# A change to a kernel

A Trainium2 kernel in Tile. Each change is traced through the code before it is run; then its result is given, and at the end why.

## The inputs

From the reference program:

~~~python
kernel_name = 'mk_conv_preact_d4_conv_nchw192_6d5073'
~~~

The reference program's inputs, by name, type and shape:

~~~text
x: float32 [2, 192, 96, 96]
L0_conv_w_reduce: float32 [180, 192]
L0_conv_b_reduce: float32 [180]
L0_conv_w_offset: float32 [360, 180]
L0_conv_b_offset: float32 [360]
L0_conv_w_dcnw: float32 [180, 180, 3, 3]
L0_conv_b_dcnw: float32 [180]
L0_conv_w_dcnh: float32 [180, 180, 3, 3]
L0_conv_b_dcnh: float32 [180]
L0_conv_w_expand: float32 [192, 180]
L0_conv_b_expand: float32 [192]
L0_conv_w_attn: float32 [2, 180]
L0_conv_b_attn: float32 [2]
L1_conv_merge_w: float32 [192, 192, 1, 1]
L1_conv_merge_b: float32 [192]
L2_conv_Wk: float32 [192, 192]
L2_conv_Wv: float32 [192, 192]
L2_conv_Wr: float32 [192, 192]
L2_conv_Wo: float32 [192, 192]
L2_conv_ln_g: float32 [192]
L2_conv_ln_b: float32 [192]
L2_conv_w_decay: float32 [192]
L2_conv_u: float32 [192]
L3_conv_W_in: float32 [768, 192]
L3_conv_conv_w: float32 [384, 1, 4]
L3_conv_conv_b: float32 [384]
L3_conv_W_x: float32 [44, 384]
L3_conv_W_dt: float32 [384, 12]
L3_conv_b_dt: float32 [384]
L3_conv_A_log: float32 [384, 16]
L3_conv_D: float32 [384]
L3_conv_W_out: float32 [192, 384]
~~~

## The kernel

This version passes the check below. Parts that the changes do not touch are left out, as marked.

~~~python
from contextlib import ExitStack
import concourse.bass as bass
from concourse import mybir
from concourse.masks import make_identity
F32 = mybir.dt.float32
I32 = mybir.dt.int32
AF = mybir.ActivationFunctionType
ALU = mybir.AluOpType
AX = mybir.AxisListType
PSUM = bass.MemoryType.PSUM
DRAM = bass.MemoryType.DRAM
B, C, H, W = 2, 192, 96, 96
HW = H * W
P = 128
CH = 96
CM, MH = 180, 90
G, CG, KK = 10, 18, 9
NS = 2 * G * KK
PITCH = 106
FRAME = 4
CW = 194
QW = 98
REACH = 2
PS = 4
WS = PS + 2 * REACH
WN = WS * WS
MIDDLE = (WS - 1) / 2
LT = P
TILES = ((8, 16), (4, 32), (32, 4))
STRIPS = 12
# ... lines 31 to 36 stand in the diff
EPS = 1e-5
DI, NST, DTR = 384, 16, 12
ND = DI // P
def rows_of(ap, n):
    return bass.AP(ap.tensor, ap.offset, [[0, n], [1, ap.size()]])
def halves(ap):
    return ap.rearrange("(k p) t -> p k t", k=2)
class Net:
    def __init__(self, tc, ctx, ins):
        self.tc, self.nc, self.ins = tc, tc.nc, ins
        nc = self.nc
        self.const = ctx.enter_context(tc.tile_pool(name="const", bufs=1))
        self.dram = ctx.enter_context(tc.tile_pool(name="dram", bufs=1, space=DRAM))
# ... lines 50 to 54 left out
    def load(self, name, shape, src=None, pool=None):
        t = (pool or self.const).tile(shape, F32, name=f"sb_{name}")
        self.nc.sync.dma_start(out=t, in_=self.ins[name] if src is None else src)
        return t
    def load_halves(self, name, n, pool=None):
        return self.load(name, [CH, 2, n], halves(self.ins[name]), pool)
    def new_stats(self, layer, b):
        return self.const.tile([CH, 2, N512, 6], F32, name=f"stats{layer}_{b}")
    def gn(self, layer, b, stats):
        nc, tc = self.nc, self.tc
        sc = self.const.tile([CH, 2], F32, name=f"gn_s{layer}_{b}")
        bi = self.const.tile([CH, 2], F32, name=f"gn_b{layer}_{b}")
        with tc.tile_pool(name=f"gn{layer}{b}", bufs=1) as sm, tc.tile_pool(
            name=f"gnp{layer}{b}", bufs=1, space=PSUM
        ) as ps:
            mv = sm.tile([CH, 2, 2], F32, name="mv")
            for k in range(2):
                nc.vector.bn_aggr(mv[:, k, :], stats[:, k].rearrange("p n s -> p (n s)"))
            pm = ps.tile([CH, 2], F32, name="pm")
            nc.tensor.matmul(pm, self.gmat, mv[:, :, 0], start=True, stop=True)
            mean = sm.tile([CH, 2], F32, name="mean")
            nc.vector.tensor_copy(mean, pm)
            d = sm.tile([CH, 2], F32, name="d")
            nc.vector.tensor_tensor(d, mv[:, :, 0], mean, ALU.subtract)
            nc.vector.tensor_tensor(d, d, d, ALU.mult)
            nc.vector.tensor_tensor(d, d, mv[:, :, 1], ALU.add)
            pv = ps.tile([CH, 2], F32, name="pv")
            nc.tensor.matmul(pv, self.gmat, d, start=True, stop=True)
            sd = sm.tile([CH, 2], F32, name="sd")
            nc.scalar.activation(sd, pv, AF.Sqrt, bias=self.eps[:CH])
            nc.vector.reciprocal(sc, sd)
            nc.vector.scalar_tensor_tensor(bi, mean, -1.0, sc, ALU.mult, ALU.mult)
        return sc, bi
    def normalize(self, out, x, params, k):
        sc, bi = params
# ... lines 90 to 116 stand in the diff
            xp_d, o_d, f_d, u_d, top = [], [], [], [], []
            for b in range(B):
                xp_d.append(self.dram.tile([PITCH, PITCH, CW], F32, name=f"xp_d{b}"))
                o_d.append(self.dram.tile([OB + HW + OA, 2 * NS], F32, name=f"o_d{b}"))
                f_d.append(self.dram.tile([2, CM, HW], F32, name=f"f_d{b}"))
                u_d.append(self.dram.tile([NT * LT, 2 * NS], F32, name=f"u_d{b}"))
                top.append(wp.tile([P, 8], F32, name=f"top{b}"))
            at_d = self.dram.tile([NT * LT, 4], F32, name="at_d")
# ... lines 125 to 138 stand in the diff
                    self.near0(0, xp_d[0], o_d[0], u_d[0], f_d[0], sums[0], far, top[0], con, aside)
                self.near0(1, xp_d[1], o_d[1], u_d[1], f_d[1], sums[1], far, top[1], con)
            for b in range(B):
                rv = nc.values_load(far[0:1, b : b + 1], min_val=0, max_val=1)
                with tc.If(rv > 0):
                    self.far0(b, xp_d[b], o_d[b], f_d[b], sums[b])
            we = ctx.enter_context(tc.tile_pool(name="we0", bufs=1))
            wex = self.load(
                "w_exp", [MH, 2, C], ins["w_exp"].rearrange("(k p) o -> p k o", k=2), we
            )
            bex = self.load("b_exp", [CH, 2], pool=we)
            wat = self.load(
                "w_attn", [MH, 2, 2], ins["w_attn"].rearrange("(k p) o -> p k o", k=2), we
            )
            bat = self.load("b_attn", [P, 2], rows_of(ins["b_attn"], P), we)
            for b in range(B):
# ... lines 155 to 157 left out
    def reduce_constants(self, wn, xp_d, o_d):
        nc, tc, ins = self.nc, self.tc, self.ins
        wall = wn.tile([CH, 2, CM + 2 * NS], F32, name="wall")
        bias = wn.tile([P, CM + 2 * NS], F32, name="bias")
        with tc.tile_pool(name="wr0", bufs=1) as wr, tc.tile_pool(
            name="wrp0", bufs=2, space=PSUM
        ) as ps:
            wred = self.load_halves("w_red", CM, wr)
            bred = self.load("b_red", [MH, 2], pool=wr)
            row = self.load("b_red_row", [P, CM], rows_of(ins["b_red_row"], P), wr)
            for k in range(2):
                nc.vector.tensor_copy(
                    wall[:, k, :CM].rearrange("p (e q c) -> p e q c", e=2, c=CG),
                    wred[:, k].rearrange("p (q e c) -> p e q c", e=2, c=CG),
                )
            nc.vector.tensor_copy(
                bias[:, :CM].rearrange("p (e q c) -> p e q c", e=2, c=CG),
                row.rearrange("p (q e c) -> p e q c", e=2, c=CG),
            )
            raw = self.load(
                "w_off", [MH, 2, 2 * NS], ins["w_off"].rearrange("(k p) o -> p k o", k=2), wr
            )
            woff = wr.tile([MH, 2, 2 * NS], F32, name="woff")
            for k in range(2):
                for a in range(2):
                    for cv in range(2):
                        nc.vector.tensor_copy(
                            woff[:, k].rearrange(
                                "p (t a q c e) -> p a c t q e", t=KK, a=2, c=2, e=2
                            )[:, a, cv],
                            raw[:, k].rearrange(
                                "p (a c q e t) -> p a c t q e", a=2, c=2, t=KK, e=2
                            )[:, a, cv],
                        )
            for k in range(2):
                back = wr.tile([MH, 2, CH], F32, name="back")
                for m in range(2):
                    pt = ps.tile([P, 2 * NS], F32, name="pt")
                    nc.tensor.transpose(
                        pt[:MH, :CH], wred[:, k, m * MH : (m + 1) * MH], self.ident[:CH, :CH]
                    )
                    nc.vector.tensor_copy(back[:, m], pt[:MH, :CH])
                pt = ps.tile([P, 2 * NS], F32, name="pt")
                for m in range(2):
                    nc.tensor.matmul(pt[:CH], back[:, m], woff[:, m], start=m == 0, stop=m == 1)
                nc.vector.tensor_copy(wall[:, k, CM:], pt[:CH])
            many = wr.tile([MH, 2, P], F32, name="many")
            nc.vector.tensor_copy(many, bred.unsqueeze(2).to_broadcast([MH, 2, P]))
            pt = ps.tile([P, 2 * NS], F32, name="pt")
            for m in range(2):
                nc.tensor.matmul(pt, many[:, m], woff[:, m], start=m == 0, stop=m == 1)
            nc.vector.tensor_copy(bias[:, CM:], pt)
# ... lines 210 to 230 left out
    def reduce0(self, x, gn, wall, bias, xp_d, o_d, sb, ps, name):
        nc = self.nc
        cut = (CM + 2 * NS) // 2
        for p0 in range(0, HW, P):
            xt = sb.tile([CH, 2, P], F32, name="xt")
            nc.sync.dma_start(out=xt, in_=halves(x)[:, :, p0 : p0 + P])
            xn = sb.tile([CH, 2, P], F32, name="xn")
            for k in range(2):
                self.normalize(xn[:, k], xt[:, k], gn, k)
            xk = sb.tile([P, CW + 2 * NS], F32, name="xk")
            nc.gpsimd.memset(xk[:, CM:CW], 0.0)
            for i in range(2):
                pr = ps.tile([P, 512], F32, name=name)
                for k in range(2):
                    nc.tensor.matmul(
                        pr[:, :cut],
                        xn[:, k],
                        wall[:, k, i * cut : (i + 1) * cut],
                        start=k == 0,
                        stop=k == 1,
                    )
                if i == 0:
                    nc.vector.tensor_tensor(xk[:, :CM], pr[:, :CM], bias[:, :CM], ALU.add)
                    nc.vector.tensor_tensor(
                        xk[:, CW : CW + cut - CM], pr[:, CM:cut], bias[:, CM:cut], ALU.add
                    )
                else:
                    nc.vector.tensor_tensor(
                        xk[:, CW + cut - CM :], pr[:, :cut], bias[:, cut:], ALU.add
                    )
            nc.scalar.dma_start(out=o_d[OB + p0 : OB + p0 + P], in_=xk[:, CW:])
            at = p0
            while at < p0 + P:
                y, x0 = at // W, at % W
                n = min(W - x0, p0 + P - at)
                nc.scalar.dma_start(
                    out=xp_d[FRAME + y, FRAME + x0 : FRAME + x0 + n], in_=xk[at - p0 : at - p0 + n, :CW]
                )
                at += n
            yield
    def near_constants(self, wn, at_d):
        nc, tc, ins = self.nc, self.tc, self.ins
        con = {}
        base = wn.tile([P, len(TILES), 2, NS], F32, name="base")
        with tc.tile_pool(name="pl0", bufs=1) as tmp:
            lane = tmp.tile([P, 1], F32, name="lane")
# ... lines 277 to 292 left out
            at = tmp.tile([P, len(TILES), 4], F32, name="at")
            inner = tmp.tile([P, 2], F32, name="inner")
            whole = tmp.tile([P, 1], F32, name="whole")
            for kind, (rows, columns) in enumerate(TILES):
                row, column = at[:, kind, 0:1], at[:, kind, 2:3]
                count(row, lane, columns, rows)
                nc.vector.scalar_tensor_tensor(
                    column, row, float(-columns), lane, ALU.mult, ALU.add
                )
                for a, (v, n) in enumerate(((row, rows), (column, columns))):
                    first = at[:, kind, 2 * a + 1 : 2 * a + 2]
# ... lines 304 to 308 left out
                for a in range(2):
                    for cv in range(2):
                        nc.vector.tensor_scalar(
                            base[:, kind, a].rearrange(
                                "p (q c t e) -> p c q t e", c=2, t=KK, e=2
                            )[:, cv],
                            raw.rearrange("p (a c q e t) -> p a c q t e", a=2, c=2, t=KK, e=2)[
# ... lines 316 to 322 left out
            nt = STRIPS * 6
            ramp(corner[:, 0, :nt], [[8, STRIPS], [0, 6]], -1)
            ramp(corner[:, 1, :nt], [[0, STRIPS], [16, 6]], -1)
            nc.vector.memset(corner[:, 0, nt : nt + 3], float(W - 1))
            ramp(corner[:, 1, nt : nt + 3], [[32, 3]], -1)
            ramp(corner[:, 0, nt + 3 :], [[32, 4]], -1)
            nc.vector.memset(corner[:, 1, nt + 3 :], float(W - 1))
            where = tmp.tile([P, NT, 4], F32, name="where")
            for kind, (t0, n) in enumerate(((0, nt), (nt, 3), (nt + 3, 4))):
                for a in range(2):
                    nc.vector.tensor_tensor(
                        where[:, t0 : t0 + n, 2 * a : 2 * a + 2],
                        at[:, kind, 2 * a : 2 * a + 2].unsqueeze(1).to_broadcast([P, n, 2]),
# ... lines 336 to 339 left out
        con["base"] = base
        step = wn.tile([P, WS], F32, name="step")
        for w in range(WS):
            nc.vector.memset(step[:, w : w + 1], float(w))
        con["step"] = step
        num = wn.tile([P, NS], F32, name="num")
        ramp(num, [[1, NS]], 1)
        con["num"] = num
        numt = wn.tile([P, NT], F32, name="numt")
        ramp(numt, [[256, NT]], 0)
        con["numt"] = numt
        ones = wn.tile([P, 1], F32, name="ones")
        nc.vector.memset(ones, 1.0)
        con["ones"] = ones
        mid = wn.tile([P, 1], F32, name="mid")
        nc.vector.memset(mid, -MIDDLE)
        con["mid"] = mid
# ... lines 357 to 376 stand in the diff
        nc.vector.memset(b2, 0.0)
# ... lines 378 to 386 stand in the diff
        nc, tc = self.nc, self.tc
        with ExitStack() as ctx:
# ... lines 389 to 395 stand in the diff
            rest = CM - P
            tot1 = s1.tile([P, 2, STRIPS + 1], F32, name="tot1")
# ... lines 398 to 406 stand in the diff
                if y0 + rows > H + PS:
                    rows = PS
                    nc.gpsimd.memset(raw, 0.0)
                for t in range(KK):
                    first = OB + (y0 + 1 - t // 3) * W + x0 + 1 - t % 3
                    nc.sync.dma_start(
                        out=raw[: rows * columns, t],
                        in_=bass.AP(
                            o_d.tensor,
                            o_d.offset + first * 2 * NS + t * (2 * NS // KK),
                            [[2 * NS * W, rows], [2 * NS, columns], [1, 2 * NS // KK]],
                        ),
                    )
                u = s4.tile([P, 2, NS], F32, name="u")
                nc.vector.tensor_tensor(
                    u.rearrange("p a (s t e) -> p t (a s) e", t=KK, e=2),
                    raw.rearrange("p t (s e) -> p t s e", e=2),
                    con["base"][:, kind].rearrange("p a (s t e) -> p t (a s) e", t=KK, e=2),
                    ALU.add,
                )
                nc.sync.dma_start(
                    out=u_d[tile * LT : (tile + 1) * LT], in_=u.rearrange("p a s -> p (a s)")
                )
                away = s1.tile([P, 2, NS], F32, name="away")
                nc.scalar.activation(away, u, AF.Abs, bias=con["mid"])
                out = s1.tile([P, NS], F32, name="out")
                nc.vector.tensor_tensor(out, away[:, 0], away[:, 1], ALU.max)
                nc.vector.scalar_tensor_tensor(
                    out, out, MIDDLE, con["num"], ALU.is_gt, ALU.mult
                )
                nc.vector.max(lst[:, tile], out)
                return u
            def hats(u, l, ng):
                n = ng * 4 * KK
                h = sb.tile([P, 2, 8 * KK, WS], F32, name="h")
                hs = h[:, :, :n]
                nc.vector.tensor_tensor(
                    hs,
                    u[:, :, 8 * KK * l : 8 * KK * l + n].unsqueeze(3).to_broadcast([P, 2, n, WS]),
                    con["step"].unsqueeze(1).unsqueeze(1).to_broadcast([P, 2, n, WS]),
                    ALU.subtract,
                )
                nc.scalar.activation(hs, hs, AF.Abs)
# ... lines 450 to 456 stand in the diff
                        nc.sync.dma_start(
                            out=xw[e * WN : (e + 1) * WN, i],
                            in_=xp_d[y : y + WS, x : x + WS, e * CM // 2 : e * CM // 2 + XW],
                        )
                return xw
            def weigh(h, g):
                n = 2 * KK
# ... lines 464 to 472 left out
                st = ss.tile([P, n, LT], F32, name="st")
                for q0 in range(0, n, 4):
                    m = min(4, n - q0)
                    pt = pst.tile([P, 4, LT], F32, name="pt")
                    for q in range(m):
                        nc.tensor.transpose(
                            pt[:, q],
                            sp[:, 2 * (q0 + q) : 2 * (q0 + q) + 2].rearrange("p e w -> p (e w)"),
                            self.ident,
# ... lines 482 to 489 stand in the diff
                n = 2 * KK if ng == 2 else KK
                i = 0
                while i < len(patches):
                    m = 1 if ng == 2 else min(3, len(patches) - i)
                    pv = psv.tile([P, 512], F32, name="pv")
                    for at, (win, r0, c0, nr, ncol, _, _) in enumerate(patches[i : i + m]):
                        w = n * nr * ncol
                        for q in range(4):
                            e = q % 2
                            pair, lane, s0 = (
                                (q // 2, q * 32, 0) if ng == 2 else (0, q // 2 * 64 + e * 32, q // 2 * KK)
                            )
                            g = 2 * l + pair
                            nc.tensor.matmul(
                                pv[lane : lane + 32, at * w : (at + 1) * w],
                                xw[e * WN : (e + 1) * WN, win, g * CG : g * CG + 32],
                                sts[pair][e * WN : (e + 1) * WN].rearrange(
                                    "p s (r c) -> p s r c", c=columns
                                )[:, s0 : s0 + n, r0 : r0 + nr, c0 : c0 + ncol],
                                start=True,
                                stop=True,
                                tile_position=(e * WN, lane),
                            )
                    for at, (_, _, _, nr, ncol, vr, vc) in enumerate(patches[i : i + m]):
                        w = n * nr * ncol
                        nc.scalar.copy(
                            val[:, :n, vr : vr + nr, vc : vc + ncol],
                            pv[:, at * w : (at + 1) * w].rearrange(
                                "p (s r c) -> p s r c", s=n, c=ncol
# ... lines 519 to 541 stand in the diff
                r0, n = lo - first, hi - lo
                for at, c in parts:
                    nc.vector.tensor_tensor(
                        fa[at, c, r0 : r0 + n, W:],
                        fa[at, c, r0 : r0 + n, W:],
                        ed[at, c, lo + 2 : hi + 2],
                        ALU.add,
                    )
                for c in range(3):
                    f = s1.tile([P, 8 * W], F32, name="f")
                    nc.scalar.activation(
# ... lines 553 to 555 left out
                        bias=con["b1"][:, c : c + 1] if c < 2 else con["b2"],
# ... lines 557 to 563 left out
                    for cv in range(2) if c == 2 else (c,):
                        at = slice(cv * 64, cv * 64 + rest) if c == 2 else slice(0, P)
# ... lines 566 to 568 left out
                            else f_d[cv, :P, lo * W : hi * W],
                            in_=f[at, : n * W],
                        )
            parts = [(slice(0, P), 0), (slice(0, P), 1)]
            parts += [(slice(cv * 64, cv * 64 + rest), 2) for cv in range(2)]
            fa = s1.tile([P, 3, 10, W + 4], F32, name="fa")
            nc.gpsimd.memset(fa, 0.0)
# ... lines 576 to 645 stand in the diff
                    else:
                        to = fa[at, c, : ny + 2, 48 * j : 48 * j + nx + 2]
# ... lines 648 to 653 stand in the diff
                nc.sync.dma_start(out=sums[c, :P].unsqueeze(1), in_=t1)
            t2 = s1.tile([P, 1], F32, name="t2")
            nc.vector.tensor_reduce(t2, tot2, AX.X, ALU.add)
            for cv in range(2):
                nc.sync.dma_start(
                    out=sums[cv, P:].unsqueeze(1), in_=t2[cv * 64 : cv * 64 + rest]
                )
            more = s1.tile([P, 2], F32, name="more")
            nc.vector.tensor_reduce(
                more[:, 0:1], lst[:, :, 7:8].rearrange("p n o -> p (n o)"), AX.X, ALU.max
            )
            some = sb.tile([P, 4 * KK, WN], F32, name="sp").rearrange("p s w -> p (s w)")
            some = some[:, : NT * 8].rearrange("p (n s) -> p n s", s=8)
            nc.vector.tensor_scalar(some, lst, 0.0, None, ALU.is_gt)
            nc.vector.tensor_tensor(
                lst, lst, con["numt"].unsqueeze(2).to_broadcast([P, NT, 8]), ALU.add
# ... lines 670 to 672 left out
            nc.vector.tensor_copy(more[:, 1:2], top[:, FEW : FEW + 1])
            for _ in steps:
                pass
            m1 = s1.tile([P, 1], F32, name="m1")
            nc.vector.tensor_reduce(m1, more, AX.X, ALU.max)
            pm = pst.tile([P, 512], F32, name="pt")
            nc.tensor.transpose(pm[0:1, :P], m1, self.ident)
            m2 = s1.tile([1, 1], F32, name="m2")
# ... lines 681 to 683 left out
            pm = pst.tile([P, 512], F32, name="pt")
            nc.tensor.matmul(pm[:, 0:1], con["one"], m2, start=True, stop=True)
            none = s1.tile([P, 1], F32, name="none")
            nc.vector.tensor_scalar(none, pm[:, 0:1], -1.0, 1.0, ALU.mult, ALU.add)
            nc.vector.tensor_scalar(top, top, none, None, ALU.mult)
    def far0(self, b, xp_d, o_d, f_d, sums_d):
        nc, tc, ins = self.nc, self.tc, self.ins
        S = G * KK
        with ExitStack() as ctx:
            wp = ctx.enter_context(tc.tile_pool(name=f"w0f{b}", bufs=1))
            sb = ctx.enter_context(tc.tile_pool(name=f"d0{b}", bufs=1))
            pst = ctx.enter_context(tc.tile_pool(name=f"d0t{b}", bufs=2, space=PSUM))
            psf = ctx.enter_context(tc.tile_pool(name=f"d0f{b}", bufs=2, space=PSUM))
            quad_d = self.dram.tile([QW * QW * G, 4 * CG], F32, name=f"quad_d{b}")
# ... lines 698 to 701 left out
            wd = wp.tile([P, 2, KCH, CM], F32, name="wd")
            full = (KCH - 1) * P
            for cv in range(2):
                src = ins["w_dcn"][cv]
                nc.sync.dma_start(
                    out=wd[:, cv, : KCH - 1, :],
                    in_=src[:full].rearrange("(i p) o -> p i o", p=P),
                )
                nc.sync.dma_start(
                    out=wd[: G * KK * CG - full, cv, KCH - 1, :], in_=src[full:]
                )
            bd = self.load("b_dcn", [MH, 2, 2], pool=wp)
            sums = wp.tile([MH, 2, 2], F32, name="sums")
            nc.vector.memset(sums, 0.0)
            corner = FRAME - 1
            with tc.For_i(0, QW, 1) as y:
                q = sb.tile([QW, 4, 2, G // 2, CG], F32, name="q")
                for i in range(2):
                    nc.sync.dma_start(
                        out=q[:, 2 * i : 2 * i + 2].rearrange("x j e q c -> x j (e q c)"),
                        in_=bass.AP(
                            xp_d.tensor,
                            xp_d.offset + ((i + corner) * PITCH + corner) * CW + y * (PITCH * CW),
# ... lines 725 to 734 left out
            with tc.For_i(0, HW // P, 1) as ti:
# ... lines 736 to 768 left out
                wt = sb.tile([P, 2, 2, NS], F32, name="wt")
# ... lines 770 to 782 left out
                for cv in range(2):
# ... lines 784 to 800 left out
                    val = sb.tile([P, S, CG], F32, name="val")
# ... lines 802 to 804 left out
                    size = [min(P, S * CG - i * P) for i in range(KCH)]
                    for i0 in range(0, KCH, 4):
                        pt = pst.tile([P, 4, P], F32, name="pt")
# ... lines 808 to 843 left out
    def missed0(self, b, few, sm, sb):
# ... lines 845 to 847 left out
        def new(shape=(), dt=F32):
# ... lines 849 to 889 left out
        lane = sm.tile([P, 1], F32, name="lane")
# ... lines 891 to 899 left out
        pair, rest = split(s, 4 * KK)
        cv, rest = split(rest, 2 * KK)
        tap, odd = split(rest, 2)
        ky, kx = split(tap, 3)
# ... lines 904 to 921 left out
        spot, weight, inside, at = None, [], [], []
# ... lines 923 to 937 left out
        got = sm.tile([P, FEW, 4, CW], F32, name="got")
# ... lines 939 to 998 left out
    def expand0(self, b, x, out, f_d, sums, few, wex, bex, wat, bat, new):
        nc, tc = self.nc, self.tc
        T = 512
        with tc.tile_pool(name=f"e0{b}", bufs=3) as sb, tc.tile_pool(
            name=f"e0s{b}", bufs=1
        ) as sm, tc.tile_pool(name=f"e0p{b}", bufs=4, space=PSUM) as ps, tc.tile_pool(
            name=f"e0q{b}", bufs=1, space=PSUM
        ) as pa:
# ... lines 1007 to 1044 left out
            at = sm.tile([P, 2], F32, name="at")
# ... lines 1046 to 1072 left out
            for n in range(HW // T):
                cols = slice(n * T, (n + 1) * T)
# ... lines 1075 to 1080 left out
                xt = sb.tile([CH, 2, T], F32, name="xt")
# ... lines 1082 to 1117 left out
    def layer1(self, x, out, stats):
        nc, tc = self.nc, self.tc
        R = 16
        T = R * W
        new = [self.new_stats(2, b) for b in range(B)]
        gns = [self.gn(1, b, stats[b]) for b in range(B)]
        with tc.tile_pool(name="w1", bufs=1) as wp, tc.tile_pool(
            name="l1", bufs=2
        ) as sb, tc.tile_pool(name="l1p", bufs=4, space=PSUM) as ps:
            wm = self.load_halves("w_merge", C, wp)
            bm = self.load("b_merge", [CH, 2], pool=wp)
            for b in range(B):
                for r in range(0, H, R):
                    lo, hi = max(r - 1, 0), min(r + R + 1, H)
                    i0, n = lo - (r - 1), hi - lo
                    xt = sb.tile([CH, 2, R + 2, W], F32, name="xt")
# ... lines 1134 to 1165 left out
                    for i in range(T // 512):
                        cols = slice(i * 512, (i + 1) * 512)
# ... lines 1168 to 1192 left out
    def layer2(self, x, out, stats):
        nc, tc, ins = self.nc, self.tc, self.ins
        T = 512
        NC = HW // T
        HP = P // 2
        new = [self.new_stats(3, b) for b in range(B)]
        gns = [self.gn(2, b, stats[b]) for b in range(B)]
        with ExitStack() as ctx:
            wp = ctx.enter_context(tc.tile_pool(name="w2", bufs=1))
            sb = ctx.enter_context(tc.tile_pool(name="l2", bufs=2))
            ss = ctx.enter_context(tc.tile_pool(name="l2s", bufs=3))
# ... lines 1204 to 1208 left out
            def packed(name):
                t = wp.tile([P, 2], F32, name=f"p_{name}")
                src = ins[name]
# ... lines 1212 to 1240 left out
            def centered(put, h):
                for g in range(3):
                    pt = pm.tile([P, T], F32, name="pm")
                    n = h(g)[0].shape[-1]
                    for to, b in parts(g):
                        src = [(slice(0, P), b), (slice(b * HP, (b + 1) * HP), 2)]
                        for i, (at, k) in enumerate(src):
                            same = k == g
                            nc.tensor.matmul(
# ... lines 1250 to 1254 left out
                                tile_position=(at.start, to.start),
# ... lines 1256 to 1262 left out
            for m in range(2):
                pt = pm.tile([P, T], F32, name="pm")
                cols = slice(m * CH, (m + 1) * CH)
# ... lines 1266 to 1278 left out
            def project(wt, g, xn, pool, name):
                pe = pool.tile([P, T], F32, name=name)
                for to, b in parts(g):
                    cols = slice(0, P) if g < 2 else slice(P, C)
                    for k in range(2):
                        nc.tensor.matmul(
# ... lines 1285 to 1289 left out
                            tile_position=(0, to.start),
                        )
                return pe
            def wkv(g, xn, back, last):
# ... lines 1294 to 1323 left out
                b2 = weight(ss, "b2", -1.0, w)
# ... lines 1325 to 1345 left out
            def load(c):
                xts, xns = [], []
                for b in range(B):
                    xt = sb.tile([CH, 2, T], F32, name=f"xt{b}")
# ... lines 1350 to 1356 left out
            last = [None] * 3
# ... lines 1358 to 1363 left out
            last = [None] * 3
            for c in reversed(range(NC)):
                xt, xn = load(c)
# ... lines 1367 to 1396 left out
                for b in range(B):
                    yo = sb.tile([CH, 2, T], F32, name="yo")
                    at = slice(b * HP, (b + 1) * HP)
                    for m in range(2):
                        cols = slice(m * CH, (m + 1) * CH)
                        pt = pm.tile([P, T], F32, name="pm")
                        nc.tensor.matmul(pt[:CH], wo[:, 0, cols], h[:, b], start=True, stop=False)
                        nc.tensor.matmul(
# ... lines 1405 to 1409 left out
                            tile_position=(at.start, 0),
# ... lines 1411 to 1419 left out
    def layer3(self, x, out, stats):
        nc, tc, ins = self.nc, self.tc, self.ins
        T = 512
        NC = HW // T
        NBC = 2 * NST
        gns = [self.gn(3, b, stats[b]) for b in range(B)]
        with ExitStack() as ctx:
            wp = ctx.enter_context(tc.tile_pool(name="w3", bufs=1))
            sb = ctx.enter_context(tc.tile_pool(name="l3", bufs=2))
            s1 = ctx.enter_context(tc.tile_pool(name="l3s", bufs=1))
            sc = ctx.enter_context(tc.tile_pool(name="l3c", bufs=4))
            dr = ctx.enter_context(tc.tile_pool(name="l3d", bufs=2, space=DRAM))
            ps = ctx.enter_context(tc.tile_pool(name="l3p", bufs=1, space=PSUM))
# ... lines 1433 to 1439 left out
            src = ins["w_x"].rearrange("(d p) o -> p d o", p=P)
# ... lines 1441 to 1450 left out
            b2 = self.load("b_dt", [P, ND], pool=wp)
# ... lines 1452 to 1459 left out
            def prepare(b, c):
                xt = sb.tile([CH, 2, T], F32, name="xt")
# ... lines 1462 to 1465 left out
                us = sb.tile([P, ND, T], F32, name="us")
# ... lines 1467 to 1520 left out
            def scan(c, n, got, acc):
                _, us, _, xd, br, dl, du = got
# ... lines 1523 to 1540 left out
            def finish(b, c, got, acc):
                xt, us, zs = got[:3]
                y = s1.tile([P, ND, T], F32, name="y")
                for d in range(ND):
                    nc.vector.scalar_tensor_tensor(
                        y[:, d], us[:, d], dsk[:, d : d + 1], acc[d], ALU.mult, ALU.add
                    )
                    nc.gpsimd.tensor_tensor(y[:, d], y[:, d], zs[:, d], ALU.mult)
                for m in range(2):
                    pe = ps.tile([P, T], F32, name="pe")
                    for d in range(ND):
                        nc.tensor.matmul(
                            pe[:CH],
                            w_out[:, d, m * CH : (m + 1) * CH],
                            y[:, d],
                            start=d == 0,
                            stop=d == ND - 1,
                        )
                    nc.vector.tensor_tensor(xt[:, m], pe[:CH], xt[:, m], ALU.add)
                nc.sync.dma_start(out=halves(out[b])[:, :, c * T : (c + 1) * T], in_=xt)
            steps = [(b, c) for b in range(B) for c in range(NC)]
            got = prepare(*steps[0])
            for s, (b, c) in enumerate(steps):
# ... lines 1564 to 1570 left out
                got = then
def network(tc, ins, out):
    with ExitStack() as ctx:
# ... lines 1574 to 1576 left out
        stats = net.layer0(x, xs[0])
        stats = net.layer1(xs[0], xs[1], stats)
        stats = net.layer2(xs[1], xs[2], stats)
        net.layer3(xs[2], out, stats)
def arrays_of(inputs):
# ... lines 1582 to 1589 left out
    got = {
# ... lines 1591 to 1648 left out
~~~

## The check

Each version is built for the chip and then run in the instruction-level simulator with its race detector on. The run must end, and the outputs must be finite and agree with the reference within bounds. A version can fail by a data race, a semaphore race, a deadlock, NaN or inf, wrong values, a read of memory that it has not written, or a refusal by the build. The simulator fills memory that was never written with NaN and refuses most reads of bytes that still belong to an earlier tile. Tile gives a tile its slot at its first write; tiles of one tag take their slots in the order in which the code first writes them, while other ready work may be reordered; a deadlock over slots is found when the kernel is built.

## Change 1, to the kernel above

~~~diff
--- before.py
+++ after.py
@@ -31,6 +31,7 @@
 NT = STRIPS * 6 + 3 + 4
 XW = 104
 OB, OA = 194, 388
+MAIN = 7
 FEW = 4
 N512 = HW // 512
 KCH = -(-G * KK * CG // P)
@@ -90,27 +91,21 @@
         self.nc.vector.tensor_scalar(
             out, x, sc[:, k : k + 1], bi[:, k : k + 1], ALU.mult, ALU.add
         )
-    def stats_of(self, src, layer):
+    def stats_of(self, src, layer, b):
         nc, tc = self.nc, self.tc
-        out = []
-        with tc.tile_pool(name=f"st{layer}", bufs=3) as sb:
-            for b in range(B):
-                stats = self.new_stats(layer, b)
-                for n in range(0, N512, 3):
-                    xt = sb.tile([CH, 2, 3 * 512], F32, name="xt")
-                    nc.sync.dma_start(
-                        out=xt, in_=halves(src[b])[:, :, n * 512 : (n + 3) * 512]
-                    )
-                    for i in range(3):
-                        for k in range(2):
-                            nc.vector.bn_stats(
-                                stats[:, k, n + i, :], xt[:, k, i * 512 : (i + 1) * 512]
-                            )
-                out.append(stats)
-        return out
+        stats = self.new_stats(layer, b)
+        with tc.tile_pool(name=f"st{layer}{b}", bufs=4) as sb:
+            for n in range(0, N512, 3):
+                xt = sb.tile([CH, 2, 3 * 512], F32, name="xt")
+                nc.sync.dma_start(out=xt, in_=halves(src[b])[:, :, n * 512 : (n + 3) * 512])
+                for i in range(3):
+                    for k in range(2):
+                        nc.vector.bn_stats(
+                            stats[:, k, n + i, :], xt[:, k, i * 512 : (i + 1) * 512]
+                        )
+        return stats
     def layer0(self, x, out):
         nc, tc, ins = self.nc, self.tc, self.ins
-        stats = self.stats_of(x, 0)
         new = [self.new_stats(1, b) for b in range(B)]
         with ExitStack() as ctx:
             wp = ctx.enter_context(tc.tile_pool(name="w0", bufs=1))
@@ -125,14 +120,14 @@
             far = wp.tile([1, B], I32, name="far")
             sums = [self.dram.tile([2, CM], F32, name=f"sums_d{b}") for b in range(B)]
             with tc.tile_pool(name="wn0", bufs=1) as wn:
+                gns = [self.gn(0, 0, self.stats_of(x, 0, 0))]
                 wall, bias = self.reduce_constants(wn, xp_d, o_d)
-                gns = [self.gn(0, 0, stats[0])]
                 with tc.tile_pool(name="r0", bufs=4) as sb, tc.tile_pool(
                     name="r0p", bufs=3, space=PSUM
                 ) as ps:
                     for _ in self.reduce0(x[0], gns[0], wall, bias, xp_d[0], o_d[0], sb, ps, "pr"):
                         pass
-                gns.append(self.gn(0, 1, stats[1]))
+                gns.append(self.gn(0, 1, self.stats_of(x, 0, 1)))
                 con = self.near_constants(wn, at_d)
                 with tc.tile_pool(name="r1", bufs=2) as sb:
                     aside = (x[1], gns[1], wall, bias, xp_d[1], o_d[1], sb)
@@ -357,20 +352,16 @@
         one = wn.tile([1, P], F32, name="one")
         nc.vector.memset(one, 1.0)
         con["one"] = one
-        wd = wn.tile([P, 2, KK, 2, CM], F32, name="wd")
+        wd = wn.tile([MAIN * CG, 2, KK, CM], F32, name="wd")
         wl = wn.tile([P, KK, CM], F32, name="wl")
-        nc.gpsimd.memset(wd, 0.0)
         nc.gpsimd.memset(wl, 0.0)
         for cv in range(2):
             src = ins["w_dcn"][cv].rearrange("(g t c) o -> g c t o", g=G, t=KK)
             for g in range(G):
-                at = g % 4 * 32
-                if g < 8:
-                    dst = wd[at : at + CG, cv, :, g // 4, :]
-                else:
-                    at += cv * 64
-                    dst = wl[at : at + CG]
-                nc.sync.dma_start(out=dst, in_=src[g])
+                at = g * CG if g < MAIN else cv * 64 + (g - MAIN) * CG
+                nc.gpsimd.dma_start(
+                    out=wd[at : at + CG, cv] if g < MAIN else wl[at : at + CG], in_=src[g]
+                )
         con["wd"], con["wl"] = wd, wl
         b1 = wn.tile([P, 2], F32, name="b1")
         b2 = wn.tile([P, 1], F32, name="b2")
@@ -378,9 +369,9 @@
         rest = CM - P
         for cv in range(2):
             src = ins["b_dcn"][:, cv]
-            nc.sync.dma_start(out=b1[:MH, cv : cv + 1], in_=src[:, 0:1])
-            nc.sync.dma_start(out=b1[MH:, cv : cv + 1], in_=src[: P - MH, 1:2])
-            nc.sync.dma_start(out=b2[cv * 64 : cv * 64 + rest], in_=src[P - MH :, 1:2])
+            nc.gpsimd.dma_start(out=b1[:MH, cv : cv + 1], in_=src[:, 0:1])
+            nc.gpsimd.dma_start(out=b1[MH:, cv : cv + 1], in_=src[: P - MH, 1:2])
+            nc.gpsimd.dma_start(out=b2[cv * 64 : cv * 64 + rest], in_=src[P - MH :, 1:2])
         con["b1"], con["b2"] = b1, b2
         return con
     def near0(self, b, xp_d, o_d, u_d, f_d, sums, far, top, con, aside=None):
@@ -389,7 +380,7 @@
             sb = ctx.enter_context(tc.tile_pool(name=f"n0{b}", bufs=2))
             s1 = ctx.enter_context(tc.tile_pool(name=f"n0s{b}", bufs=1))
             ss = ctx.enter_context(tc.tile_pool(name=f"n0t{b}", bufs=3))
-            s4 = ctx.enter_context(tc.tile_pool(name=f"n0u{b}", bufs=7))
+            s4 = ctx.enter_context(tc.tile_pool(name=f"n0u{b}", bufs=3))
             pst = ctx.enter_context(tc.tile_pool(name=f"n0q{b}", bufs=3, space=PSUM))
             psv = ctx.enter_context(tc.tile_pool(name=f"n0w{b}", bufs=2, space=PSUM))
             psf = ctx.enter_context(tc.tile_pool(name=f"n0f{b}", bufs=1, space=PSUM))
@@ -398,9 +389,6 @@
             tot2 = s1.tile([P, STRIPS + 1], F32, name="tot2")
             lst = s1.tile([P, NT, 8], F32, name="lst")
             origin = FRAME - REACH
-            def shifted(ap, t, c0, ny, nx):
-                ky, kx = t // 3, t % 3
-                return ap[..., 2 - ky : 2 - ky + ny, c0 + 2 - kx : c0 + 2 - kx + nx]
             def positions(kind, tile, y0, x0):
                 rows, columns = TILES[kind]
                 raw = sb.tile([P, KK, 2 * NS // KK], F32, name="raw")
@@ -450,7 +438,7 @@
                 nc.scalar.activation(hs, hs, AF.Relu, bias=con["ones"], scale=-1.0)
                 return h
             def windows(corners):
-                xw = sb.tile([P, 25, XW], F32, name="xw")
+                xw = sb.tile([P, 8, XW], F32, name="xw")
                 for i, (y, x) in enumerate(corners):
                     y, x = y + origin, x + origin
                     for e in range(2):
@@ -482,8 +470,12 @@
                         )
                     nc.scalar.copy(st[:, q0 : q0 + m], pt[:, :m])
                 return st
-            def sample(val, u, xw, l, kind, patches):
+            def sample(u, xw, l, kind, size, patches):
                 ng = 2 if l < 2 else 1
+                val = sb.tile([P, 2 * KK * LT], F32, name="val")
+                val = val[:, : 2 * KK * size[0] * size[1]].rearrange(
+                    "p (s r c) -> p s r c", r=size[0], c=size[1]
+                )
                 h = hats(u, l, ng)
                 sts = [weigh(h, g) for g in range(ng)]
                 columns = TILES[kind][1]
@@ -519,23 +511,55 @@
                             ),
                         )
                     i += m
-            def convolve(pfs, l, val, ny, nx):
-                for m in range(2):
-                    cols = slice(0, P) if m == 0 else slice(P, CM)
-                    for t in range(KK):
-                        for cv in range(2):
-                            to = pfs[cv] if m == 0 else pfs[2][cv * 64 : cv * 64 + rest]
-                            at = slice(cv * 64, cv * 64 + 64) if l == 2 else slice(0, P)
-                            wt = con["wl"][at, t] if l == 2 else con["wd"][:, cv, t, l]
-                            nc.tensor.matmul(
-                                shifted(to, t, 0, ny, nx),
-                                wt[:, cols],
-                                val[at, t if l == 2 else cv * KK + t, :ny, :nx],
-                                start=l == 0 and t == 0,
-                                stop=l == 2 and t == KK - 1,
-                                skip_group_check=True,
-                                tile_position=(at.start, m * cv * 64),
-                            )
+                return val
+            def gathered(main, more, l, val, at):
+                n = val.shape[2] * val.shape[3]
+                val = val.rearrange("p s r c -> p s (r c)")
+                for q in range(4):
+                    g = 4 * l + q
+                    if g < MAIN:
+                        nc.sync.dma_start(
+                            out=main[g * CG : (g + 1) * CG, :, at : at + n],
+                            in_=val[q * 32 : q * 32 + CG],
+                        )
+                        continue
+                    for cv in range(2) if l < 2 else (q // 2,):
+                        e = g - MAIN if l < 2 else q % 2 + 1
+                        lane = cv * 64 + e * CG
+                        s0 = cv * KK if l < 2 else 0
+                        nc.sync.dma_start(
+                            out=more[lane : lane + CG, :, at : at + n],
+                            in_=val[q * 32 : q * 32 + CG, s0 : s0 + KK],
+                        )
+            def convolve(pfs, main, more, kind):
+                for l in range(2):
+                    for m in range(2):
+                        cols = slice(0, P) if m == 0 else slice(P, CM)
+                        for t in range(KK):
+                            ky, kx = 2 - t // 3, 2 - t % 3
+                            for cv in range(2):
+                                to = pfs[cv] if m == 0 else pfs[2][cv * 64 : cv * 64 + rest]
+                                if kind == 0:
+                                    to = to[:, ky : ky + 8, kx : kx + 48].rearrange(
+                                        "p y (e x) -> p e y x", x=16
+                                    )
+                                elif kind == 1:
+                                    to = to[:, ky : ky + 2, kx : kx + 96].rearrange(
+                                        "p y (e x) -> p e y x", x=32
+                                    )
+                                else:
+                                    to = to[:, ky : ky + H + 2, kx : kx + 2]
+                                at = slice(cv * 64, cv * 64 + (G - MAIN) * CG) if l else slice(0, MAIN * CG)
+                                wt = con["wl"][at, t] if l else con["wd"][:, cv, t]
+                                nc.tensor.matmul(
+                                    to,
+                                    wt[:, cols],
+                                    more[at, t] if l else main[:, cv * KK + t],
+                                    start=l == 0 and t == 0,
+                                    stop=l == 1 and t == KK - 1,
+                                    skip_group_check=True,
+                                    tile_position=(at.start, m * cv * 64),
+                                )
             def done(i, fa, ed):
                 first = 8 * i - 2
                 lo, hi = max(first, 0), min(first + 8, H)
@@ -576,70 +600,41 @@
             ed = s1.tile([P, 3, H + 4, 4], F32, name="ed")
             nt = STRIPS * 6
             def plan(kind, i, j):
-                tiles, corners = [], []
-                if kind == 2:
-                    for m in range(4):
-                        patches = []
-                        for a in range(8 if m < 3 else 1):
-                            y = 32 * m + 4 * a
-                            patches.append((len(corners), 4 * a, 0, 4 if y < 96 else 2, 2, y, 0))
-                            corners.append((y - 1, W - 1))
-                        tiles.append((nt + 3 + m, patches))
-                    return tiles, corners, (H + 2, 2)
+                tiles = []
                 rows, columns = TILES[kind]
-                for e in range(3):
-                    patches = []
-                    for a in range(8):
+                for e in range(4 if kind == 2 else 3):
+                    patches, corners = [], []
+                    for a in range(8 if kind < 2 or e < 3 else 1):
                         r, c = a // (columns // 4) * 4, a % (columns // 4) * 4
-                        x = (48 * j if kind == 0 else 0) + columns * e + c
-                        y = 8 * i + r if kind == 0 else W
+                        y = (8 * i, W, 32 * e)[kind] + r
+                        x = (48 * j + 16 * e, 32 * e, W)[kind] + c
                         patches.append(
-                            (
-                                len(corners),
-                                r,
-                                c,
-                                4 if kind == 0 else 2,
-                                4,
-                                r,
-                                columns * e + c,
-                            )
+                            (a, r, c, min(4, H + 2 - y), min(4, W + 2 - x), r, c)
                         )
                         corners.append((y - 1, x - 1))
-                    tiles.append((6 * i + 3 * j + e if kind == 0 else nt + e, patches))
-                return tiles, corners, (8, 48) if kind == 0 else (2, 96)
-            def ahead(kind, i, j):
-                tiles, corners, size = plan(kind, i, j)
-                xw = windows(corners)
-                us = [
-                    positions(kind, tile, *corners[patches[0][0]]) for tile, patches in tiles
-                ]
-                return xw, us, tiles, size
-            chunks = [(2, 0, 0)]
-            chunks += [(0, i, j) for i in range(STRIPS) for j in range(2)] + [(1, STRIPS, 0)]
-            got = ahead(*chunks[0])
-            steps = self.reduce0(*aside, pst, "pt") if aside else iter(())
-            for n, (kind, i, j) in enumerate(chunks):
-                xw, us, tiles, (ny, nx) = got
+                    size = (
+                        min(rows, H + 2 - corners[0][0] - 1),
+                        min(columns, W + 2 - corners[0][1] - 1),
+                    )
+                    tiles.append(
+                        ((6 * i + 3 * j + e, nt + e, nt + 3 + e)[kind], corners, size, patches)
+                    )
+                return tiles
+            def ahead(kind, tile):
+                number, corners = tile[:2]
+                return windows(corners), positions(kind, number, *corners[0])
+            def finish(kind, i, j, main, more):
                 if i and j == 0:
                     nc.gpsimd.tensor_copy(fa[:, :, :2], fa[:, :, 8:])
                     nc.gpsimd.memset(fa[:, :, 2:], 0.0)
+                ny, nx = ((8, 48), (2, 96), (H + 2, 2))[kind]
                 pfs = [
                     psf.tile([P, 512], F32, name=f"pf{c}")[:, : (ny + 2) * (nx + 2)].rearrange(
                         "p (y x) -> p y x", x=nx + 2
                     )
                     for c in range(3)
                 ]
-                for l in range(3):
-                    val = s1.tile([P, 2 * KK * 8 * 48], F32, name="val")
-                    val = val[:, : 2 * KK * ny * nx].rearrange(
-                        "p (s y x) -> p s y x", y=ny, x=nx
-                    )
-                    for (tile, patches), u in zip(tiles, us):
-                        sample(val, u, xw, l, kind, patches)
-                    next(steps, None)
-                    if l == 1 and n + 1 < len(chunks):
-                        got = ahead(*chunks[n + 1])
-                    convolve(pfs, l, val, ny, nx)
+                convolve(pfs, main, more, kind)
                 for at, c in parts:
                     if kind == 2:
                         nc.vector.tensor_copy(ed[at, c], pfs[c][at])
@@ -648,6 +643,34 @@
                         nc.vector.tensor_tensor(to, to, pfs[c][at], ALU.add)
                 if kind == 1 or j:
                     done(i, fa, ed)
+            chunks = [(2, 0, 0)]
+            chunks += [(0, i, j) for i in range(STRIPS) for j in range(2)] + [(1, STRIPS, 0)]
+            work = [(chunk, e, tile) for chunk in chunks for e, tile in enumerate(plan(*chunk))]
+            got = ahead(work[0][0][0], work[0][2])
+            steps = self.reduce0(*aside, pst, "pt") if aside else iter(())
+            last = None
+            for n, (chunk, e, tile) in enumerate(work):
+                xw, u = got
+                kind = chunk[0]
+                size, patches = tile[2:]
+                if e == 0:
+                    before, offset = last, 0
+                    main = s1.tile([MAIN * CG, 2 * KK * 3 * LT], F32, name="main")
+                    more = s1.tile([P, KK * 3 * LT], F32, name="more")
+                    all_ = (3 * LT, 3 * 64, 2 * (H + 2))[kind]
+                    main = main[:, : 2 * KK * all_].rearrange("p (s n) -> p s n", n=all_)
+                    more = more[:, : KK * all_].rearrange("p (s n) -> p s n", n=all_)
+                    last = (*chunk, main, more)
+                for l in range(3):
+                    val = sample(u, xw, l, kind, size, patches)
+                    if l == 0 and e == 0 and before:
+                        finish(*before)
+                    gathered(main, more, l, val, offset)
+                    if l == 1 and n + 1 < len(work):
+                        got = ahead(work[n + 1][0][0], work[n + 1][2])
+                offset += size[0] * size[1]
+                next(steps, None)
+            finish(*last)
             for c in range(2):
                 t1 = s1.tile([P, 1], F32, name="t1")
                 nc.vector.tensor_reduce(t1, tot1[:, c], AX.X, ALU.add)
~~~

### Trace

1. Hunks in diff order.
 - `MAIN = 7` is added.
 - `stats_of` takes `b`, uses pool `st{layer}{b}` with bufs=4, and returns one stats tile. `layer0` calls it inside pool `wn0`, once before `reduce_constants` and once after the `r0` pool.
 - `wd` shrinks to [126, 2, 9, 180] and loses its memset. `wl` is repacked at 18-row steps. Weight and bias loads move to the gpsimd queue.
 - Pool `n0u` goes from 7 to 3 bufs. `shifted` goes. `xw` holds 8 windows instead of 25.
 - `val` becomes per-tile in `sb` (bufs=2). `gathered` copies it by DMA into `main` and `more` in `s1` (bufs=1).
 - `convolve` has two contraction passes and uses reordered PSUM views.
 - `plan`, `ahead` and the main loop work tile by tile, and `finish` once per chunk.

2. Stats. Does the second call still supply what `gn` reads? N512 is 18, so n = 0, 3, .., 15 and i = 0..2 write all 18 entries for both k. `gn(0, 1, self.stats_of(x, 0, 1))` runs after those writes. Pool names `st00` and `st01` differ. `new_stats` keeps its names in `const`. Closed for the printed lines. Lines 155 to 157 of `layer0` are left out.

3. Weights. `at = g * CG if g < MAIN`: g=0 gives rows 0..17, g=6 gives 108..125, so all 126 rows of `wd` are written for both cv and the lost memset is not missed. For `wl`, g=7, 8, 9 give 0, 18, 36 plus cv*64, ending at 53 or 117. Each `src[g]` is [18, 9, 180], equal to both destinations. The `wl` memset precedes the DMAs that overwrite it, and Tile tracks that WAW. The loads neither cast nor transpose, so the gpsimd queue is legal. Arbitrary start partitions occur only on DMA destinations.

4. Geometry in `plan`.
 - Kind 0, i=0, j=0, e=0: y=0, x=0, size (8, 16). Middle, i=6, j=1, e=1: x=64, size (8, 16). Last, i=11, j=1, e=2: y=88, x=80, and min(16, 18)=16. Eight 4x4 patches cover 8x16.
 - Kind 1: y=96, nr=min(4, 2)=2, c=4a, size (2, 32).
 - Kind 2: e=0..2 have 8 patches, 4 rows by 2 columns, size (32, 2). For e=3, y=96 gives nr=2 and size (2, 2), one patch.
 Offsets sum to 384, 192 and 3*64+4=196. `all_` is 384, 192 and 2*98=196. Every column of the views is filled. Tile numbers 6i+3j+e, 72+e and 75+e match the old ones, and `corners[0]` is the old first corner. At most 8 corners fit `xw`. The last window spans rows 97..104 of 106.

5. Does `val` have every element that `gathered` reads? The PSUM copies write all 128 lanes, since q*32 with width 32 covers them. For l<2, n=18 slots are written. For l=2 only slots 0..8 are, and `gathered` reads `s0 = 0` to KK there, so slots 9..17 are never read. The view uses exactly the tile's size, so `(r c)` is contiguous.

6. Group mapping. For l<2, lane q holds pair q//2 and parity q%2: actual group 2*(2l+pair)+e = 4l+q. This is `g = 4 * l + q`.
 - l=0 fills groups 0..3, l=1 q=0..2 fills 4..6.
 - l=1 q=3 is g=7, written to `more` lanes cv*64 from slots cv*9..cv*9+8.
 - l=2: q//2 is cv and q%2 is group 8 or 9, going to lane cv*64+18 or +36.
 These rows match `wl` exactly. Rows 54..63 and 118..127 of `more` stay unwritten, but `slice(cv * 64, cv * 64 + (G - MAIN) * CG)` stops at 54 and 118. Slot order cv*KK+t is what `main[:, cv * KK + t]` reads.

7. PSUM views. Kind 0: 10x50=500 floats. `to[:, ky : ky + 8, kx : kx + 48]` split into e, y, x enumerates e*128+y*16+x, the order of the gathered tile. Kind 1: 4x98=392, order e*64+y*32+x. Kind 2: 100x4=400, order y*2+x, and consecutive 32-row tiles continue it. ky = 2-t//3 is the removed shift. Is a moving [126, 384] against an output [128, 3, 8, 16] accepted? The kept matmul in `sample` already pairs a flat output with a three-dimensional moving operand of equal count, so equal counts rather than equal shapes matter there. The reverse pairing is not printed elsewhere and carries a small residual risk. Three free dimensions also fit the tensor form.

8. Accumulation flags. `start` is at l=0, t=0 and `stop` at l=1, t=8. The first tap clears the bank's bits on its quadrants, and the Trainium skill (PSUM) says a later write without that flag overwrites where the bit is clear and adds where set. Later shifted taps therefore fill border elements correctly. The union of shifts covers the whole (ny+2)x(nx+2) view. In `pfs[2]`, cv=0 writes partitions 0..51 and cv=1 writes 64..115: disjoint quadrants, so neither clear harms the other.

9. Row tiles. At l=1, K=54 at row 0 or row 64. For m=0 they write `pfs[0]` and `pfs[1]`, separate banks. For m=1 they write bank `pfs[2]`, quadrants 0-1 and 2-3, with positions (0, 0) and (64, 64). The Trainium skill on PSUM warns of two row tiles in one bank × quadrant; the quadrants differ here. Its tiling quotation is stricter, that different row tiles may not use one bank at once. The removed `convolve` issued the same pair at l=2, with the same starts and banks, so this exposure is unchanged in kind, though not proved safe by that. K=54 still occupies a 64-row tile.

10. Slots. Can the single `main` slot deadlock? At e=0 of a new chunk, the code runs `sample`, then `finish(*before)`, then the first `gathered`. The first write of the new `main` and `more` therefore follows every reader of the old ones in code order, and those readers need no new `main`. `finish` uses `pfs` with bufs=1; its old readers are the copies in the prior `finish`. `u`: at l=1 the next is created while the current is still needed for l=2; two live, three slots. `xw`: two live, two slots, and the third's first write comes after the first's last read. `val`: one awaits its gather when the next is written. No cycle.

11. Name `more` is also used later: `more = s1.tile([P, 2], F32, name="more")`. Does it clobber? The tag's slot is sized to the larger tile, and its first write comes after `finish(*last)`, the last read of the big one. No later read of the big tile exists. Closed.

12. Chunk order. `finish` runs kind 2 first, filling `ed`; then (0, i, 0) shifts `fa` when i>0; (0, i, 1) calls `done(i)`; finally kind 1 with i=12 calls `done(12)`. `before` is consulted only with e==0, and `last` is rebuilt there. `next(steps)` runs 4+72+3=79 times for 72 yields, and `for _ in steps` still drains.

13. Space near the peak, per partition. Reductions: `wd` 25920→12960 (-12960), `xw` 2*(10400-3328)=14144, `u` 4*1440=5760, `val` 27648→18432 (-9216). Total -42080. Additions: `main` 18*384*4=27648, `more` 9*384*4=13824, total 41472. Net about -600 bytes. The `st` pool is 4*12288=49152 bytes but is open only while the pools of `near0` are not. PSUM in near0 stays 3+2+3=8 banks.

14. Weighing: no fault found. The riskiest new access is the single-buffered `main`/`more` written by DMA while the preceding chunk's matmuls may still read it; Tile's slot release closes it. What remains is builder acceptance of the reshaped matmul output. The forecast is a pass.

Verdict before the run: it passes the check (chance of passing: 88 in 100).

### Result

The version passed the check. It also gave the right result on a Trainium2 chip.

## Why change 1 passed

A near version read memory that it had not written, or went out of bounds:

~~~text
RuntimeError: Attempt to read data for sbuf tensor more_2018 (id: 297) accessed memory that's partially uninitialized
~~~

From that version to this one:

~~~diff
--- before.py
+++ after.py
@@ -550,5 +550,5 @@
                                 else:
                                     to = to[:, ky : ky + H + 2, kx : kx + 2]
-                                at = slice(cv * 64, cv * 64 + 64) if l else slice(0, MAIN * CG)
+                                at = slice(cv * 64, cv * 64 + (G - MAIN) * CG) if l else slice(0, MAIN * CG)
                                 wt = con["wl"][at, t] if l else con["wd"][:, cv, t]
                                 nc.tensor.matmul(
~~~

The place most likely to break is the second contraction pass. `gathered` writes `more` only at `lane = cv * 64 + e * CG`, with e = 0, 1, 2 and 18 rows each. That fills rows 0..53 and 64..117. Nothing writes rows 54..63 or 118..127, and `more` has no memset. The line that keeps it right is `at = slice(cv * 64, cv * 64 + (G - MAIN) * CG) if l else slice(0, MAIN * CG)`: 3 * 18 = 54 rows, so both `more[at, t]` and the weights stop where the data stops.

The near version differs in that line alone, with `cv * 64 + 64`. Its matmul operand takes in the ten unwritten rows of each half, and the message says so: `more_2018` is "partially uninitialized". The zeros of `nc.gpsimd.memset(wl, 0.0)` on the matching weight rows did not help, because the check refuses the read itself. The old `convolve` could take 64 rows, since it read `val`, whose 32-row lanes the `nc.scalar.copy` calls fill entirely.

The rule comes from the statement of the check and the message: every byte that a plain matmul (not a transpose) reads through an operand such as `more[at, t]` must have been written. The near version on a chip: not run.

The trace in hindsight. Step 6 decided it: it listed rows 54..63 and 118..127 of `more` as unwritten and closed on the slice ending at 54 and 118. Steps 4 and 5 supplied the column side: 384, 192 and 196 columns filled, nine slots read at l=2. Step 13 recounts to 42080 bytes saved against 41472 added.

The simulator pass settles step 7's doubt about builder acceptance of the reshaped matmul output. Step 9 left two row tiles in one bank, in different quadrants, open; the chip run gave the right result with that pairing, which is evidence for this kernel, not a general rule. Step 2 noted that lines 155 to 157 are left out; the verdict did not rest on them.

To carry over. When a change packs matmul operand rows more tightly into a tile without a memset, compare the rows its DMAs write with the partition slice the matmul reads; zero weights on the surplus rows do not excuse reading them.
